# Uniform split of adjacency tiles per chunk, and double-buffered node and x block loads in a graph layer with layer norm

A Trainium2 kernel in raw Bass, reviewed for correctness before it was run.

## The reference

~~~python
import numpy as np
import jax
import jax.numpy as jnp
def _softmax(x, axis=-1):
    return jax.nn.softmax(x, axis=axis)
def _gelu(x):
    return jax.nn.gelu(x, approximate=True)
def _silu(x):
    return jax.nn.silu(x)
def _sigmoid(x):
    return jax.nn.sigmoid(x)
def _layernorm(x, axis=-1, eps=1e-05):
    m = jnp.mean(x, axis=axis, keepdims=True)
    v = jnp.var(x, axis=axis, keepdims=True)
    return (x - m) / jnp.sqrt(v + eps)
def _scatter_add(tgt, idx, src, axis=0):
    return tgt.at[idx].add(src)
def _segment_sum(src, seg, n):
    return jax.ops.segment_sum(src, seg, n)
kernel_name = 'mk_adj_resnorm_d1_adj_r2_32e0d1'
def setup_inputs(seed: int=0):
    np.random.seed(seed)
    _w = jnp.asarray
    def _rec_inputs():
        import jax
        import jax.numpy as jnp
        _gk = jax.random.key(seed)
        x = -8.776e-05 + 1 * jax.random.normal(jax.random.fold_in(_gk, 1), (8192, 128), jnp.float32)
        _a = jax.random.bernoulli(jax.random.fold_in(_gk, 2), 0.000244141, (8192, 8192))
        _a = jnp.logical_or(_a, jnp.eye(8192, dtype=bool))
        _af = _a.astype(jnp.float32)
        _af = _af * jax.random.uniform(jax.random.fold_in(_gk, 3), (8192, 8192), jnp.float32, 0.05, 1)
        adj = _af
        return (x, adj)
    x, adj = _rec_inputs()
    def _L0_gnn_setup():
        import jax, jax.numpy as jnp
        import numpy as np
        N = 10000
        D = 128
        F = 128
        K = F // 8
        key = jax.random.key(seed)
        k1, k2, k3, k4, k5 = jax.random.split(key, 5)
        h = jax.random.normal(k1, (N, D), dtype=jnp.float32)
        adj = jax.random.uniform(k2, (N, N), dtype=jnp.float32)
        W1 = jax.random.normal(k3, (D, K), dtype=jnp.float32) * 0.05
        W2 = jax.random.normal(k4, (K, D, F), dtype=jnp.float32) * 0.05
        b = jax.random.normal(k5, (K, F), dtype=jnp.float32) * 0.05
        return {'h': h, 'adj': adj, 'W1': W1, 'W2': W2, 'b': b}
    _L0_gnn_all = _L0_gnn_setup()
    _L0_gnn_in = {k: v for k, v in _L0_gnn_all.items() if k in ('W1', 'W2', 'b')}
    del _L0_gnn_all
    return {'x': x, 'adj': adj, 'L0_gnn_W1': _L0_gnn_in['W1'], 'L0_gnn_W2': _L0_gnn_in['W2'], 'L0_gnn_b': _L0_gnn_in['b']}
def reference(x, adj, L0_gnn_W1, L0_gnn_W2, L0_gnn_b):
    import jax
    import jax.numpy as jnp
    def _L0_gnn_ref(h, adj, W1, W2, b):
        import jax, jax.numpy as jnp
        import numpy as np
        N = 10000
        D = 128
        F = 128
        K = F // 8
        node = h @ W1
        hw = jnp.einsum('nc,kcf->nkf', h, W2)
        x = jnp.einsum('nk,nkf->nf', node, hw)
        x = adj @ x
        x = x + node @ b
        return jax.nn.relu(x)
    x = _layernorm(x + _L0_gnn_ref(x, adj, L0_gnn_W1, L0_gnn_W2, L0_gnn_b), axis=-1)
    return x
_drawn_inputs = setup_inputs
def setup_inputs(seed=0):
    import zlib
    import numpy as np
    out = dict(_drawn_inputs(seed))
    spreads = {}
    factors = {}
    for name, (base, spread) in spreads.items():
        noise = np.random.default_rng([zlib.crc32(name.encode()), seed]).standard_normal(out[name].shape)
        drawn = base * np.exp(spread * noise) if base else spread * noise
        out[name] = jnp.asarray(drawn.astype(out[name].dtype))
    for name, factor in factors.items():
        out[name] = (out[name] * factor).astype(out[name].dtype)
    return out
~~~

## The kernel before

This version passed the check below.

~~~python
from contextlib import ExitStack
import concourse.bass as bass
from concourse import mybir
F32 = mybir.dt.float32
F32R = mybir.dt.float32r
ALU = mybir.AluOpType
ACT = mybir.ActivationFunctionType
P = 128
SQ = 32
NG = P // SQ
ROWS = 512
RG = ROWS // SQ
QT = ROWS // P
COLS = 1024
GC = COLS // NG
TC = COLS // P
HT = TC // 2
SPLITS = (5, 6, 5, 6, 5, 6, 5, 6)
LO_POOL = (4, 5, 4, 4, 4, 5, 4, 4)
SPLIT = max(SPLITS)
WHOLE = min(SPLITS)
ARING = 4
TRING = 2
SRING = 8
EPS = 1e-05
def graph_norm_kernel(nc, x, adj, W1, W2, b, out):
    N, D = x.shape
    K, _, F = W2.shape
    CH = N // COLS
    NB = N // ROWS
    KB = 512 // F
    KG = K // KB
    ORDER = (0, 2, 1, 3)
    KA = K // 2
    KV = K - KA
    HIS = 1 + (SPLIT > WHOLE)
    LOS = 1 + HIS
    SUMS = 2
    FOLDS = 2
    assert D == P and F == P and N % COLS == 0 and NB % 2 == 0
    LO_DVE = tuple(n - m for n, m in zip(SPLITS, LO_POOL))
    assert KG == len(ORDER) and KA == 8 and len(SPLITS) == CH == len(LO_POOL)
    assert (2 * sum(SPLITS)) % SRING == 0 and CH % ARING == 0 and CH % TRING == 0
    def count(per_chunk, blk, c):
        if c < 0:
            blk, c = blk - 1, c + CH
        return sum(per_chunk) * blk + sum(per_chunk[:c])
    def place(par, c, t):
        return (sum(SPLITS) * par + sum(SPLITS[:c]) + t) % SRING
    adj_v = adj.rearrange("(n r i) (c g j) -> n c g i r j", r=RG, i=SQ, c=CH, g=NG)
    x_cols = x.rearrange("(c g t i) d -> c g i t d", g=NG, t=TC, i=SQ)
    x_rows = x.rearrange("(n q p) d -> n p q d", q=QT, p=P)
    out_rows = out.rearrange("(n q p) d -> n p q d", q=QT, p=P)
    node_dram = nc.dram_tensor("node_transposed", [K, N], F32).ap()
    node_store_v = node_dram.rearrange("k (c g h i) -> c h k g i", g=NG, h=2, i=HT * SQ)
    node_load_v = node_dram.rearrange("k (n i) -> n k i", i=ROWS)
    with ExitStack() as ctx:
        def sem(name):
            return ctx.enter_context(nc.semaphore(name))
        def sb(name, shape, dtype=F32, scope=ctx):
            return scope.enter_context(nc.sbuf_tensor(name, shape, dtype))
        a_ring = sb("a_ring", [P, ARING, RG, GC])
        mix_hi = sb("mix_hi", [P, CH, SPLIT, F], F32R)
        mix_lo = sb("mix_lo", [P, CH, SPLIT, F], F32R)
        mix_f32 = sb("mix_f32", [P, CH, TC - WHOLE, F])
        b_sb = sb("b_sb", [K, F])
        ones = sb("ones", [P, P])
        ident = sb("ident", [P, P])
        eps_sb = sb("eps_sb", [P, 1])
        nodeT = sb("nodeT", [K, 2, NG, HT * SQ])
        node_blk = sb("node_blk", [K, ROWS])
        x_blk = sb("x_blk", [P, QT, D])
        relu_sb = sb("relu_sb", [P, ROWS])
        y_sb = sb("y_sb", [P, QT, F])
        o_sb = sb("o_sb", [P, QT, F])
        stats = sb("stats", [P, QT, 6])
        mv = sb("mv", [P, QT, 2])
        std = sb("std", [P, QT])
        rstd = sb("rstd", [P, QT])
        with ExitStack() as early:
            w2_hi = sb("w2_hi", [P, K, F], F32R, early)
            w2_lo = sb("w2_lo", [P, K, F], F32R, early)
            w1_sb = sb("w1_sb", [P, K], scope=early)
            xc = sb("xc", [P, 2, HT, D], scope=early)
            xT = sb("xT", [P, 2, HT, P], scope=early)
            xT_hi = sb("xT_hi", [P, 2, HT, P], F32R, early)
            xT_lo = sb("xT_lo", [P, 2, HT, P], F32R, early)
            node = sb("node", [P, 2, HT, K], scope=early)
            scaled = sb("scaled", [P, 2, KA, F], scope=early)
            w2_sb = scaled[:].rearrange("p s k f -> p (s k) f")
            folded_sum = sb("folded_sum", [P, 2, 2, F], scope=early)
            part = sb("part", [P, 2, 2, F], scope=early)
            mix_raw = sb("mix_raw", [P, WHOLE, F], scope=early)
        hi_ring = sb("hi_ring", [P, SRING, ROWS], F32R)
        lo_ring = sb("lo_ring", [P, SRING, ROWS], F32R)
        t_ring = [sb(f"t_ring{s}", [P, TC, ROWS]) for s in reversed(range(TRING))][::-1]
        bank = [ctx.enter_context(nc.psum_tensor(f"bank{i}", [P, 512], F32)) for i in range(7)]
        acc = bank[0:2]
        prod = bank[0:4]
        turned_x = bank[4]
        node_ps = bank[5]
        nodeT_ps = bank[6]
        turned_o = bank[6]
        w1_in = sem("w1_in")
        w2_in = sem("w2_in")
        ones_set = sem("ones_set")
        ident_set = sem("ident_set")
        w2_hi_done = sem("w2_hi_done")
        w2_lo_done = sem("w2_lo_done")
        x_in = [sem(f"x_in{h}") for h in range(2)]
        x_turned = sem("x_turned")
        xT_copied = sem("xT_copied")
        xT_hi_done = sem("xT_hi_done")
        xT_lo_done = sem("xT_lo_done")
        node_done = sem("node_done")
        nodeT_copied = sem("nodeT_copied")
        node_copied = sem("node_copied")
        node_stored = [sem(f"node_stored{h}") for h in range(2)]
        prod_done = sem("prod_done")
        scaled_done = sem("scaled_done")
        folded = sem("folded")
        added = sem("added")
        summed = sem("summed")
        mix_lo_done = sem("mix_lo_done")
        mix_hi_done = sem("mix_hi_done")
        a_in = [sem(f"a_in{s}") for s in range(ARING)]
        transposed = sem("transposed")
        hi_done = sem("hi_done")
        lo_pool = sem("lo_pool")
        lo_dve = sem("lo_dve")
        native_used = sem("native_used")
        split_used = sem("split_used")
        node_in = sem("node_in")
        xb_in = sem("xb_in")
        acc_done = sem("acc_done")
        relu_done = sem("relu_done")
        o_turned = sem("o_turned")
        y_done = sem("y_done")
        stats_done = sem("stats_done")
        mv_done = sem("mv_done")
        std_done = sem("std_done")
        rstd_done = sem("rstd_done")
        normed = sem("normed")
        out_stored = sem("out_stored")
        UPC = 2
        def load_adj(eng, blk, c, groups):
            s = c % ARING
            for g in groups:
                eng.dma_start(a_ring[SQ * g:SQ * (g + 1), s], adj_v[blk, c, g]).then_inc(a_in[s], 16)
        def load_x_chunk(eng, c):
            for h in range(2):
                for g in range(NG):
                    eng.dma_start(xc[SQ * g:SQ * (g + 1), h],
                                  x_cols[c, g, :, HT * h:HT * (h + 1), :]).then_inc(x_in[h], 16)
        def next_chunk(blk, c):
            return (blk, c + ARING) if c + ARING < CH else (blk + 1, c + ARING - CH)
        TILES = TC * CH
        block = ctx.enter_context(nc.Block())
        @block.sync
        def _(sp):
            load_x_chunk(sp, 0)
            sp.dma_start(w1_sb[:], W1).then_inc(w1_in, 16)
            sp.dma_start(w2_sb, W2.rearrange("k c f -> c k f")).then_inc(w2_in, 16)
            sp.dma_start(b_sb[:], b).then_inc(w2_in, 16)
            def store_node(c, h):
                sp.wait_ge(nodeT_copied, 2 * c + h + 1)
                sp.dma_start(node_store_v[c, h], nodeT[:, h]).then_inc(node_stored[h], 16)
            def turn_over(c):
                sp.wait_ge(x_turned, 2 * c)
                load_x_chunk(sp, c)
                for h in range(2):
                    store_node(c - 1, h)
            turn_over(1)
            for c in range(ARING):
                load_adj(sp, 0, c, (0, 1))
            with sp.Fori(2, CH) as c:
                turn_over(c)
            for h in range(2):
                store_node(CH - 1, h)
            for h in range(2):
                sp.wait_ge(node_stored[h], 16 * CH)
            def store_out(blk):
                sp.wait_ge(normed, blk + 1)
                sp.dma_start(out_rows[blk], o_sb[:]).then_inc(out_stored, 16)
            def step(blk, par, first, last):
                for c in range(CH):
                    if not (last and c + ARING >= CH):
                        sp.wait_ge(transposed, UPC * (CH * blk + c + 1))
                        load_adj(sp, *next_chunk(blk, c), (0, 1))
                    if c == 4:
                        sp.wait_ge(acc_done, blk)
                        sp.dma_start(node_blk[:], node_load_v[blk]).then_inc(node_in, 16)
                    if c == 6:
                        sp.wait_ge(y_done, blk)
                        sp.dma_start(x_blk[:], x_rows[blk]).then_inc(xb_in, 16)
                    if c == CH - 1 and not (first and par == 0):
                        store_out(blk - 1)
            for par in range(2):
                step(par, par, True, False)
            with sp.Fori(1, NB // 2 - 1) as pair:
                for par in range(2):
                    step(2 * pair + par, par, False, False)
            for par in range(2):
                step(NB - 2 + par, par, False, par == 1)
            store_out(NB - 1)
            sp.wait_ge(out_stored, 16 * NB)
        @block.gpsimd
        def _(pool):
            nc.gpsimd.memset(eps_sb[:], EPS)
            nc.gpsimd.memset(ones[:], 1.0).then_inc(ones_set, 1)
            pool.wait_ge(ones_set, 1)
            nc.gpsimd.affine_select(out=ident[:], in_=ones[:], compare_op=ALU.is_equal, fill=0.0, base=0,
                                    pattern=[[-1, P]], channel_multiplier=1).then_inc(ident_set, 1)
            def lo_of_x(c, h, first):
                u = 2 * c + h
                pool.wait_ge(xT_hi_done, u + 1)
                if not first:
                    pool.wait_ge(prod_done, KG * HT * (u - 1))
                nc.gpsimd.tensor_tensor(xT_lo[:, h], xT[:, h], xT_hi[:, h], ALU.subtract).then_inc(xT_lo_done, 1)
            def fold(c, t, first):
                tile = TC * c + t
                par = t % 2
                sc = scaled[:, par]
                pool.wait_ge(scaled_done, KA * (tile + 1))
                nc.gpsimd.tensor_tensor(sc[:, 0:4], sc[:, 0:4], sc[:, 4:8], ALU.add).then_inc(folded, 1)
                pool.wait_ge(folded, FOLDS * tile + 1)
                if not (first and t < 2):
                    pool.wait_ge(summed, SUMS * (tile - 1))
                nc.gpsimd.tensor_tensor(folded_sum[:, par], sc[:, 0:2], sc[:, 2:4], ALU.add).then_inc(folded, 1)
            def lo_of_mix(c, t0, t1):
                pool.wait_ge(mix_hi_done, HIS * c + 1)
                nc.gpsimd.tensor_tensor(mix_lo[:, c, t0:t1], mix_raw[:, t0:t1], mix_hi[:, c, t0:t1],
                                        ALU.subtract).then_inc(mix_lo_done, 1)
            def lo_of_whole(c):
                pool.wait_ge(mix_hi_done, HIS * (c + 1))
                nc.gpsimd.tensor_tensor(mix_lo[:, c, WHOLE:SPLIT], mix_f32[:, c, 0:SPLIT - WHOLE],
                                        mix_hi[:, c, WHOLE:SPLIT], ALU.subtract).then_inc(mix_lo_done, 1)
            def fold_chunk(c, first, last):
                for t in range(TC):
                    if t % HT == 1 and not (last and t > HT):
                        h = 1 - t // HT
                        lo_of_x(c + t // HT, h, first and h == 1)
                    fold(c, t, first)
                    if t == TC - 2:
                        lo_of_mix(c, 0, 2)
                lo_of_mix(c, 2, WHOLE)
                if SPLIT > WHOLE:
                    lo_of_whole(c)
            lo_of_x(0, 0, True)
            fold_chunk(0, True, False)
            with pool.Fori(1, CH - 1) as c:
                fold_chunk(c, False, False)
            fold_chunk(CH - 1, False, True)
            pool.wait_ge(summed, SUMS * TILES)
            pool.wait_ge(mix_lo_done, LOS * CH)
            def step(blk, par, first):
                for c in range(CH):
                    for t in range(LO_POOL[c]):
                        i = count(SPLITS, blk, c) + t
                        s = place(par, c, t)
                        pool.wait_ge(hi_done, i + 1)
                        if not (first and i < SRING):
                            pool.wait_ge(split_used, i - SRING + 1)
                        nc.gpsimd.tensor_tensor(lo_ring[:, s], t_ring[c % TRING][:, t], hi_ring[:, s],
                                                ALU.subtract).then_inc(lo_pool, 1)
            for par in range(2):
                step(par, par, True)
            with pool.Fori(1, NB // 2) as pair:
                for par in range(2):
                    step(2 * pair + par, par, False)
        @block.scalar
        def _(act):
            def copy_x(c, h, first):
                u = 2 * c + h
                act.wait_ge(x_turned, u + 1)
                if not first:
                    act.wait_ge(prod_done, KG * HT * (u - 1))
                    act.wait_ge(xT_lo_done, u - 1)
                nc.scalar.copy(xT[:, h].rearrange("p t n -> p (t n)"), turned_x[:]).then_inc(xT_copied, 1)
            def hi_of_x(c, h):
                act.wait_ge(xT_copied, 2 * c + h + 1)
                nc.scalar.copy(xT_hi[:, h], xT[:, h]).then_inc(xT_hi_done, 1)
            def copy_node(c, h, first):
                u = 2 * c + h
                act.wait_ge(node_done, u + 1)
                if not first:
                    act.wait_ge(scaled_done, KA * HT * (u - 1))
                    act.wait_ge(added, KV * HT * (u - 1))
                nc.scalar.copy(node[:, h].rearrange("p t k -> p (t k)"),
                               node_ps[:, 0:HT * K]).then_inc(node_copied, 1)
            def copy_nodeT(c, h, first):
                act.wait_ge(node_done, 2 * c + h + 1)
                if not first:
                    act.wait_ge(node_stored[h], 16 * c)
                nc.scalar.copy(nodeT[:, h].rearrange("k g (t i) -> k t g i", t=HT),
                               nodeT_ps[0:K, :].rearrange("k (t g i) -> k t g i", t=HT, g=NG)
                               ).then_inc(nodeT_copied, 1)
            def hi_of_mix(c):
                act.wait_ge(summed, SUMS * (TC * c + WHOLE))
                nc.scalar.copy(mix_hi[:, c, 0:WHOLE], mix_raw[:]).then_inc(mix_hi_done, 1)
            def hi_of_whole(c):
                act.wait_ge(summed, SUMS * (TC * c + SPLIT))
                nc.scalar.copy(mix_hi[:, c, WHOLE:SPLIT], mix_f32[:, c, 0:SPLIT - WHOLE]).then_inc(mix_hi_done, 1)
            def scale_bank(c, t, q, first):
                tile = TC * c + t
                h, par = t // HT, t % 2
                if t % HT == 0:
                    act.wait_ge(node_copied, 2 * c + h + 1)
                if first and t == 0:
                    act.wait_ge(w2_lo_done, KG)
                if not (first and t < 2):
                    act.wait_ge(folded, FOLDS * (tile - 1))
                act.wait_ge(prod_done, KG * tile + ORDER.index(q) + 1)
                for k in range(KB * q, KB * (q + 1)):
                    nc.scalar.activation(scaled[:, par, k], prod[q][:, F * (k % KB):F * (k % KB + 1)],
                                         ACT.Copy, scale=node[:, h, t % HT, k:k + 1]).then_inc(scaled_done, 1)
            def scale_chunk(c, first, last):
                for t in range(TC):
                    scale_bank(c, t, 0, first)
                    h = 1 - t // HT
                    nxt = (c + t // HT, h)
                    more = not (last and h == 0)
                    other = first and h == 1
                    if more and t % HT == 1:
                        hi_of_x(*nxt)
                    if more and t % HT == 2:
                        copy_node(*nxt, other)
                    if more and t % HT == 3:
                        copy_nodeT(*nxt, other)
                    scale_bank(c, t, 1, first)
                    if more and t % HT == 0:
                        copy_x(*nxt, other)
                    if t == WHOLE + 1:
                        hi_of_mix(c)
                    if SPLIT > WHOLE and t == TC - 1:
                        hi_of_whole(c)
            copy_x(0, 0, True)
            hi_of_x(0, 0)
            act.wait_ge(w2_in, 32)
            for q in ORDER:
                nc.scalar.copy(w2_hi[:, KB * q:KB * (q + 1)], w2_sb[:, KB * q:KB * (q + 1)]).then_inc(w2_hi_done, 1)
            copy_node(0, 0, True)
            copy_nodeT(0, 0, True)
            scale_chunk(0, True, False)
            for c in range(ARING):
                load_adj(act, 0, c, (2, 3))
            with act.Fori(1, CH - 1) as c:
                scale_chunk(c, False, False)
            scale_chunk(CH - 1, False, True)
            act.wait_ge(summed, SUMS * TILES)
            act.wait_ge(mix_lo_done, LOS * CH)
            def relu(blk, par):
                act.wait_ge(acc_done, blk + 1)
                act.wait_ge(o_turned, blk)
                nc.scalar.activation(relu_sb[:], acc[par][:], ACT.Relu).then_inc(relu_done, 1)
            def deviation(blk):
                act.wait_ge(mv_done, QT * (blk + 1))
                act.wait_ge(rstd_done, blk)
                nc.scalar.activation(std[:], mv[:, :, 1], ACT.Sqrt, bias=eps_sb[:]).then_inc(std_done, 1)
            def step(blk, par, first, last):
                for c in range(CH):
                    u = CH * blk + c
                    act.wait_ge(transposed, UPC * (u + 1))
                    if not (last and c + ARING >= CH):
                        load_adj(act, *next_chunk(blk, c), (2, 3))
                    for t in range(SPLITS[c]):
                        i = count(SPLITS, blk, c) + t
                        s = place(par, c, t)
                        if not (first and i < SRING):
                            act.wait_ge(split_used, i - SRING + 1)
                        nc.scalar.copy(hi_ring[:, s], t_ring[c % TRING][:, t]).then_inc(hi_done, 1)
                    if c == 1 and not (first and par == 0):
                        relu(blk - 1, 1 - par)
                    if c == 4 and not (first and par == 0):
                        deviation(blk - 1)
            for par in range(2):
                step(par, par, True, False)
            with act.Fori(1, NB // 2 - 1) as pair:
                for par in range(2):
                    step(2 * pair + par, par, False, False)
            for par in range(2):
                step(NB - 2 + par, par, False, par == 1)
            relu(NB - 1, 1)
            deviation(NB - 1)
        @block.vector
        def _(dve):
            def transpose(blk, c, h, first):
                if not (first and c < TRING):
                    if h == 1:
                        dve.wait_ge(hi_done, count(SPLITS, blk, c - TRING + 1))
                        dve.wait_ge(lo_pool, count(LO_POOL, blk, c - TRING + 1))
                        dve.wait_ge(lo_dve, count(LO_DVE, blk, c - TRING + 1))
                    else:
                        dve.wait_ge(native_used, CH * blk + c - TRING + 1)
                tiles = slice(SPLITS[c], TC) if h == 0 else slice(0, SPLITS[c])
                src = a_ring[:, c % ARING].rearrange("p r (t i) -> p t r i", i=SQ)[:, tiles]
                nc.vector.transpose(t_ring[c % TRING][:, tiles].rearrange("p t (r i) -> p t r i", i=SQ), src
                                    ).then_inc(transposed, 1)
            def combine(c, t, first):
                tile = TC * c + t
                h, par = t // HT, t % 2
                if not (first and t < 2):
                    dve.wait_ge(summed, SUMS * (tile - 1))
                for n in range(KV):
                    k = KA + n
                    if k % KB == 0:
                        dve.wait_ge(prod_done, KG * tile + ORDER.index(k // KB) + 1)
                    if not (first and t == 0 and n < 2):
                        dve.wait_ge(added, KV * tile + n - 1)
                    src = prod[k // KB][:, F * (k % KB):F * (k % KB + 1)]
                    factor = node[:, h, t % HT, k:k + 1]
                    dst = part[:, par, n % 2]
                    if n < 2:
                        ins = nc.vector.tensor_scalar(dst, src, factor, None, ALU.mult)
                    else:
                        ins = nc.vector.scalar_tensor_tensor(out=dst, in0=src, scalar=factor, in1=dst,
                                                             op0=ALU.mult, op1=ALU.add)
                    ins.then_inc(added, 1)
                    if not (first and t == 0):
                        last_c, last_t = (c, t - 1) if t else (c - 1, TC - 1)
                        if n == KB - 1:
                            join(last_c, last_t)
                        if n == KB + 1:
                            complete(last_c, last_t)
            def join(c, t):
                tile = TC * c + t
                dve.wait_ge(added, KV * (tile + 1))
                dve.wait_ge(folded, FOLDS * (tile + 1))
                nc.vector.tensor_tensor(part[:, t % 2], part[:, t % 2], folded_sum[:, t % 2],
                                        ALU.add).then_inc(summed, 1)
            def complete(c, t):
                dve.wait_ge(summed, SUMS * (TC * c + t) + 1)
                dst = mix_raw[:, t] if t < WHOLE else mix_f32[:, c, t - WHOLE]
                nc.vector.tensor_tensor(dst, part[:, t % 2, 0], part[:, t % 2, 1], ALU.add).then_inc(summed, 1)
            def combine_chunk(c, first, last):
                for t in range(TC):
                    if t % HT == 0:
                        dve.wait_ge(node_copied, 2 * c + t // HT + 1)
                    if t == 1 and not first:
                        dve.wait_ge(mix_lo_done, LOS * c)
                    combine(c, t, first)
                    if last and t in (2, 5):
                        if t == 2:
                            dve.wait_ge(a_in[0], 16 * NG)
                        transpose(0, 0, t // 3, True)
            for n, q in enumerate(ORDER):
                dve.wait_ge(w2_hi_done, n + 1)
                w = slice(KB * q, KB * (q + 1))
                nc.vector.tensor_tensor(w2_lo[:, w], w2_sb[:, w], w2_hi[:, w], ALU.subtract).then_inc(w2_lo_done, 1)
            combine_chunk(0, True, False)
            with dve.Fori(1, CH - 1) as c:
                combine_chunk(c, False, False)
            combine_chunk(CH - 1, False, True)
            join(CH - 1, TC - 1)
            complete(CH - 1, TC - 1)
            dve.wait_ge(summed, SUMS * TILES)
            dve.wait_ge(mix_lo_done, LOS * CH)
            def lo_parts(blk, par, c, first):
                for t in range(LO_POOL[c], SPLITS[c]):
                    i = count(SPLITS, blk, c) + t
                    s = place(par, c, t)
                    dve.wait_ge(hi_done, i + 1)
                    if not (first and i < SRING):
                        dve.wait_ge(split_used, i - SRING + 1)
                    nc.vector.tensor_tensor(lo_ring[:, s], t_ring[c % TRING][:, t], hi_ring[:, s],
                                            ALU.subtract).then_inc(lo_dve, 1)
            def finish(pair, par, stage):
                blk = 2 * pair + par
                if stage == 0:
                    dve.wait_ge(o_turned, blk + 1)
                    dve.wait_ge(xb_in, 16 * (blk + 1))
                    nc.vector.tensor_tensor(y_sb[:].rearrange("p q f -> p (q f)"), turned_o[:],
                                            x_blk[:].rearrange("p q f -> p (q f)"), ALU.add
                                            ).then_inc(y_done, 1)
                if stage == 1:
                    dve.wait_ge(y_done, blk + 1)
                    for q in range(QT):
                        nc.vector.bn_stats(stats[:, q], y_sb[:, q]).then_inc(stats_done, 1)
                if stage == 2:
                    for q in range(QT):
                        nc.vector.bn_aggr(mv[:, q], stats[:, q]).then_inc(mv_done, 1)
                if stage == 3:
                    dve.wait_ge(std_done, blk + 1)
                    nc.vector.reciprocal(rstd[:], std[:]).then_inc(rstd_done, 1)
                if stage == 4:
                    dve.wait_ge(rstd_done, blk + 1)
                    dve.wait_ge(out_stored, 16 * blk)
                    for q in range(QT):
                        ins = nc.vector.tensor_scalar(o_sb[:, q], y_sb[:, q], mv[:, q, 0:1],
                                                      rstd[:, q:q + 1], ALU.subtract, ALU.mult)
                    ins.then_inc(normed, 1)
            def before_variances(blk):
                dve.wait_ge(stats_done, QT * (blk + 1))
                dve.wait_ge(std_done, blk)
            STAGE_AT = {8: 0, 9: 1, 10: 2, 12: 3, 14: 4}
            def step(pair, par, first):
                blk = 2 * pair + par
                for c in range(CH):
                    early = first and c == 0
                    dve.wait_ge(a_in[c % ARING], 16 * NG * (CH // ARING * blk + c // ARING + 1))
                    for h in range(2):
                        stage = STAGE_AT.get(UPC * c + h)
                        if stage == 2 and not first:
                            before_variances(blk - 1)
                        if not early:
                            transpose(blk, c, h, first)
                        if stage is not None and not first:
                            finish(pair - 1 + par, 1 - par, stage)
                    if c:
                        lo_parts(blk, par, c - 1, first)
                    elif not first:
                        lo_parts(blk - 1, 1 - par, CH - 1, False)
            for par in range(2):
                step(0, par, par == 0)
            with dve.Fori(1, NB // 2) as pair:
                for par in range(2):
                    step(pair, par, False)
            lo_parts(NB - 1, 1, CH - 1, False)
            for stage in range(5):
                if stage == 2:
                    before_variances(NB - 1)
                finish(NB // 2 - 1, 1, stage)
        @block.tensor
        def _(pe):
            def turn_x(c, h):
                u = 2 * c + h
                pe.wait_ge(x_in[h], 16 * NG * (c + 1))
                pe.wait_ge(xT_copied, u)
                for t in range(HT):
                    ins = nc.tensor.transpose(turned_x[:, P * t:P * (t + 1)], xc[:, h, t], ident[:])
                ins.then_inc(x_turned, 1)
            def make_node(c, h):
                u = 2 * c + h
                pe.wait_ge(xT_copied, u + 1)
                pe.wait_ge(node_copied, u)
                pe.wait_ge(nodeT_copied, u)
                nc.tensor.matmul(nodeT_ps[0:K, :], w1_sb[:], xT[:, h].rearrange("p t n -> p (t n)"),
                                 start=True, stop=True)
                for t in range(HT):
                    ins = nc.tensor.matmul(node_ps[:, K * t:K * (t + 1)], xT[:, h, t], w1_sb[:],
                                           start=True, stop=True)
                ins.then_inc(node_done, 1)
            def products(c, t, first):
                h = t // HT
                if t % HT == 0:
                    pe.wait_ge(xT_hi_done, 2 * c + h + 1)
                    pe.wait_ge(xT_lo_done, 2 * c + h + 1)
                hi, lo = xT_hi[:, h, t % HT], xT_lo[:, h, t % HT]
                for n, q in enumerate(ORDER):
                    if first and t == 0:
                        pe.wait_ge(w2_lo_done, n + 1)
                    elif q < KG // 2:
                        pe.wait_ge(scaled_done, KA * (TC * c + t - 1) + KB * (q + 1))
                    else:
                        pe.wait_ge(added, KV * (TC * c + t - 1) + KB * (q - KG // 2 + 1))
                    w = slice(KB * q, KB * (q + 1))
                    w_hi = w2_hi[:, w].rearrange("p k f -> p (k f)")
                    w_lo = w2_lo[:, w].rearrange("p k f -> p (k f)")
                    nc.tensor.matmul(prod[q][:], lo, w_hi, start=True, stop=False)
                    nc.tensor.matmul(prod[q][:], hi, w_lo, start=False, stop=False)
                    nc.tensor.matmul(prod[q][:], hi, w_hi, start=False, stop=True).then_inc(prod_done, 1)
            def mix_chunk(c, first, last):
                for t in range(TC):
                    products(c, t, first)
                    h = 1 - t // HT
                    if not (last and h == 0):
                        if t % HT == 0:
                            turn_x(c + t // HT, h)
                        if t % HT == 1:
                            make_node(c + t // HT, h)
            pe.wait_ge(ident_set, 1)
            turn_x(0, 0)
            pe.wait_ge(w1_in, 16)
            make_node(0, 0)
            mix_chunk(0, True, False)
            with pe.Fori(1, CH - 1) as c:
                mix_chunk(c, False, False)
            mix_chunk(CH - 1, False, True)
            pe.wait_ge(summed, SUMS * TILES)
            pe.wait_ge(mix_lo_done, LOS * CH)
            def turn_result(blk):
                pe.wait_ge(relu_done, blk + 1)
                pe.wait_ge(y_done, blk)
                for q in range(QT):
                    ins = nc.tensor.transpose(turned_o[:, P * q:P * (q + 1)], relu_sb[:, P * q:P * (q + 1)],
                                              ident[:])
                ins.then_inc(o_turned, 1)
            def step(pair, par, first):
                blk = 2 * pair + par
                if not first:
                    pe.wait_ge(relu_done, blk - 1)
                sums = acc[par][:]
                for c in range(CH):
                    u = CH * blk + c
                    pe.wait_ge(transposed, UPC * u + 1)
                    for t in range(SPLITS[c], TC):
                        ins = nc.tensor.matmul(sums, mix_f32[:, c, t - WHOLE], t_ring[c % TRING][:, t],
                                               start=(c == 0 and t == SPLITS[c]), stop=False)
                    ins.then_inc(native_used, 1)
                    for t in range(SPLITS[c]):
                        s = place(par, c, t)
                        pe.wait_ge(hi_done, count(SPLITS, blk, c) + t + 1)
                        if t < LO_POOL[c]:
                            pe.wait_ge(lo_pool, count(LO_POOL, blk, c) + t + 1)
                        else:
                            pe.wait_ge(lo_dve, count(LO_DVE, blk, c) + t - LO_POOL[c] + 1)
                        nc.tensor.matmul(sums, mix_lo[:, c, t], hi_ring[:, s], start=False, stop=False)
                        nc.tensor.matmul(sums, mix_hi[:, c, t], lo_ring[:, s], start=False, stop=False)
                        nc.tensor.matmul(sums, mix_hi[:, c, t], hi_ring[:, s], start=False, stop=False
                                         ).then_inc(split_used, 1)
                    if c == 1 and not (first and par == 0):
                        turn_result(blk - 1)
                pe.wait_ge(node_in, 16 * (blk + 1))
                nc.tensor.matmul(sums, b_sb[:], node_blk[:], start=False, stop=True
                                 ).then_inc(acc_done, 1)
            for par in range(2):
                step(0, par, True)
            with pe.Fori(1, NB // 2) as pair:
                for par in range(2):
                    step(pair, par, False)
            turn_result(NB - 1)
def kernel(x, adj, L0_gnn_W1, L0_gnn_W2, L0_gnn_b):
    import numpy as np
    import concourse.bacc as bacc
    from concourse.bass_utils import run_bass_kernel_spmd
    nc = bacc.Bacc("TRN2", target_bir_lowering=False, num_devices=1)
    arrays = {"x": x, "adj": adj, "W1": L0_gnn_W1, "W2": L0_gnn_W2, "b": L0_gnn_b}
    arrays = {name: np.ascontiguousarray(a) for name, a in arrays.items()}
    ins = [nc.dram_tensor(name, a.shape, mybir.dt.from_np(a.dtype), kind="ExternalInput").ap()
           for name, a in arrays.items()]
    out = nc.dram_tensor("out", x.shape, F32, kind="ExternalOutput").ap()
    graph_norm_kernel(nc, *ins, out)
    return run_bass_kernel_spmd(nc, [arrays], core_ids=[0]).results[0]["out"]
~~~

## The change

Every 1024-column chunk now sends five of its eight transposed tiles through the hi/lo float32r path and three through native float32 matmuls, in place of the alternating five and six. Pool makes four of the low parts and Vector makes the fifth, so ring slots and semaphore targets become plain multiples of the chunk number. The node and x blocks used at the end of each row block get two buffers with one semaphore each. The sync engine can then fetch them early in the block instead of waiting for the previous block to release them.

~~~diff
--- before.py
+++ after.py
@@ -14,12 +14,11 @@
 COLS = 1024
 GC = COLS // NG
 TC = COLS // P
 HT = TC // 2
-SPLITS = (5, 6, 5, 6, 5, 6, 5, 6)
-LO_POOL = (4, 5, 4, 4, 4, 5, 4, 4)
-SPLIT = max(SPLITS)
-WHOLE = min(SPLITS)
+SPLIT = 5
+LOP = 4
+NATIVE = TC - SPLIT
 ARING = 4
 TRING = 2
 SRING = 8
 EPS = 1e-05
@@ -32,22 +31,13 @@
     KG = K // KB
     ORDER = (0, 2, 1, 3)
     KA = K // 2
     KV = K - KA
-    HIS = 1 + (SPLIT > WHOLE)
-    LOS = 1 + HIS
     SUMS = 2
     FOLDS = 2
     assert D == P and F == P and N % COLS == 0 and NB % 2 == 0
-    LO_DVE = tuple(n - m for n, m in zip(SPLITS, LO_POOL))
-    assert KG == len(ORDER) and KA == 8 and len(SPLITS) == CH == len(LO_POOL)
-    assert (2 * sum(SPLITS)) % SRING == 0 and CH % ARING == 0 and CH % TRING == 0
-    def count(per_chunk, blk, c):
-        if c < 0:
-            blk, c = blk - 1, c + CH
-        return sum(per_chunk) * blk + sum(per_chunk[:c])
-    def place(par, c, t):
-        return (sum(SPLITS) * par + sum(SPLITS[:c]) + t) % SRING
+    assert KG == len(ORDER) and KA == 8 and LOP == SPLIT - 1
+    assert (SPLIT * CH) % SRING == 0 and CH % ARING == 0 and CH % TRING == 0
     adj_v = adj.rearrange("(n r i) (c g j) -> n c g i r j", r=RG, i=SQ, c=CH, g=NG)
     x_cols = x.rearrange("(c g t i) d -> c g i t d", g=NG, t=TC, i=SQ)
     x_rows = x.rearrange("(n q p) d -> n p q d", q=QT, p=P)
     out_rows = out.rearrange("(n q p) d -> n p q d", q=QT, p=P)
@@ -61,16 +51,16 @@
             return scope.enter_context(nc.sbuf_tensor(name, shape, dtype))
         a_ring = sb("a_ring", [P, ARING, RG, GC])
         mix_hi = sb("mix_hi", [P, CH, SPLIT, F], F32R)
         mix_lo = sb("mix_lo", [P, CH, SPLIT, F], F32R)
-        mix_f32 = sb("mix_f32", [P, CH, TC - WHOLE, F])
+        mix_f32 = sb("mix_f32", [P, CH, NATIVE, F])
         b_sb = sb("b_sb", [K, F])
         ones = sb("ones", [P, P])
         ident = sb("ident", [P, P])
         eps_sb = sb("eps_sb", [P, 1])
         nodeT = sb("nodeT", [K, 2, NG, HT * SQ])
-        node_blk = sb("node_blk", [K, ROWS])
-        x_blk = sb("x_blk", [P, QT, D])
+        node_blk = sb("node_blk", [K, 2, ROWS])
+        x_blk = sb("x_blk", [P, 2, QT, D])
         relu_sb = sb("relu_sb", [P, ROWS])
         y_sb = sb("y_sb", [P, QT, F])
         o_sb = sb("o_sb", [P, QT, F])
         stats = sb("stats", [P, QT, 6])
@@ -89,9 +79,9 @@
             scaled = sb("scaled", [P, 2, KA, F], scope=early)
             w2_sb = scaled[:].rearrange("p s k f -> p (s k) f")
             folded_sum = sb("folded_sum", [P, 2, 2, F], scope=early)
             part = sb("part", [P, 2, 2, F], scope=early)
-            mix_raw = sb("mix_raw", [P, WHOLE, F], scope=early)
+            mix_raw = sb("mix_raw", [P, SPLIT, F], scope=early)
         hi_ring = sb("hi_ring", [P, SRING, ROWS], F32R)
         lo_ring = sb("lo_ring", [P, SRING, ROWS], F32R)
         t_ring = [sb(f"t_ring{s}", [P, TC, ROWS]) for s in reversed(range(TRING))][::-1]
         bank = [ctx.enter_context(nc.psum_tensor(f"bank{i}", [P, 512], F32)) for i in range(7)]
@@ -129,10 +119,10 @@
         lo_pool = sem("lo_pool")
         lo_dve = sem("lo_dve")
         native_used = sem("native_used")
         split_used = sem("split_used")
-        node_in = sem("node_in")
-        xb_in = sem("xb_in")
+        node_in = [sem(f"node_in{s}") for s in range(2)]
+        xb_in = [sem(f"xb_in{s}") for s in range(2)]
         acc_done = sem("acc_done")
         relu_done = sem("relu_done")
         o_turned = sem("o_turned")
         y_done = sem("y_done")
@@ -186,14 +176,16 @@
                 for c in range(CH):
                     if not (last and c + ARING >= CH):
                         sp.wait_ge(transposed, UPC * (CH * blk + c + 1))
                         load_adj(sp, *next_chunk(blk, c), (0, 1))
-                    if c == 4:
-                        sp.wait_ge(acc_done, blk)
-                        sp.dma_start(node_blk[:], node_load_v[blk]).then_inc(node_in, 16)
-                    if c == 6:
-                        sp.wait_ge(y_done, blk)
-                        sp.dma_start(x_blk[:], x_rows[blk]).then_inc(xb_in, 16)
+                    if c == 0:
+                        if not first:
+                            sp.wait_ge(acc_done, blk - 1)
+                        sp.dma_start(node_blk[:, par], node_load_v[blk]).then_inc(node_in[par], 16)
+                    if c == 3:
+                        if not first:
+                            sp.wait_ge(y_done, blk - 1)
+                        sp.dma_start(x_blk[:, par], x_rows[blk]).then_inc(xb_in[par], 16)
                     if c == CH - 1 and not (first and par == 0):
                         store_out(blk - 1)
             for par in range(2):
                 step(par, par, True, False)
@@ -227,48 +219,41 @@
                 if not (first and t < 2):
                     pool.wait_ge(summed, SUMS * (tile - 1))
                 nc.gpsimd.tensor_tensor(folded_sum[:, par], sc[:, 0:2], sc[:, 2:4], ALU.add).then_inc(folded, 1)
             def lo_of_mix(c, t0, t1):
-                pool.wait_ge(mix_hi_done, HIS * c + 1)
+                pool.wait_ge(mix_hi_done, c + 1)
                 nc.gpsimd.tensor_tensor(mix_lo[:, c, t0:t1], mix_raw[:, t0:t1], mix_hi[:, c, t0:t1],
                                         ALU.subtract).then_inc(mix_lo_done, 1)
-            def lo_of_whole(c):
-                pool.wait_ge(mix_hi_done, HIS * (c + 1))
-                nc.gpsimd.tensor_tensor(mix_lo[:, c, WHOLE:SPLIT], mix_f32[:, c, 0:SPLIT - WHOLE],
-                                        mix_hi[:, c, WHOLE:SPLIT], ALU.subtract).then_inc(mix_lo_done, 1)
             def fold_chunk(c, first, last):
                 for t in range(TC):
                     if t % HT == 1 and not (last and t > HT):
                         h = 1 - t // HT
                         lo_of_x(c + t // HT, h, first and h == 1)
                     fold(c, t, first)
                     if t == TC - 2:
                         lo_of_mix(c, 0, 2)
-                lo_of_mix(c, 2, WHOLE)
-                if SPLIT > WHOLE:
-                    lo_of_whole(c)
+                lo_of_mix(c, 2, SPLIT)
             lo_of_x(0, 0, True)
             fold_chunk(0, True, False)
             with pool.Fori(1, CH - 1) as c:
                 fold_chunk(c, False, False)
             fold_chunk(CH - 1, False, True)
             pool.wait_ge(summed, SUMS * TILES)
-            pool.wait_ge(mix_lo_done, LOS * CH)
-            def step(blk, par, first):
+            pool.wait_ge(mix_lo_done, 2 * CH)
+            def step(blk):
                 for c in range(CH):
-                    for t in range(LO_POOL[c]):
-                        i = count(SPLITS, blk, c) + t
-                        s = place(par, c, t)
+                    for t in range(LOP):
+                        u = CH * blk + c
+                        i = SPLIT * u + t
+                        s = (SPLIT * c + t) % SRING
                         pool.wait_ge(hi_done, i + 1)
-                        if not (first and i < SRING):
+                        if not (isinstance(i, int) and i < SRING):
                             pool.wait_ge(split_used, i - SRING + 1)
                         nc.gpsimd.tensor_tensor(lo_ring[:, s], t_ring[c % TRING][:, t], hi_ring[:, s],
                                                 ALU.subtract).then_inc(lo_pool, 1)
-            for par in range(2):
-                step(par, par, True)
-            with pool.Fori(1, NB // 2) as pair:
-                for par in range(2):
-                    step(2 * pair + par, par, False)
+            step(0)
+            with pool.Fori(1, NB) as blk:
+                step(blk)
         @block.scalar
         def _(act):
             def copy_x(c, h, first):
                 u = 2 * c + h
@@ -295,13 +280,10 @@
                 nc.scalar.copy(nodeT[:, h].rearrange("k g (t i) -> k t g i", t=HT),
                                nodeT_ps[0:K, :].rearrange("k (t g i) -> k t g i", t=HT, g=NG)
                                ).then_inc(nodeT_copied, 1)
             def hi_of_mix(c):
-                act.wait_ge(summed, SUMS * (TC * c + WHOLE))
-                nc.scalar.copy(mix_hi[:, c, 0:WHOLE], mix_raw[:]).then_inc(mix_hi_done, 1)
-            def hi_of_whole(c):
                 act.wait_ge(summed, SUMS * (TC * c + SPLIT))
-                nc.scalar.copy(mix_hi[:, c, WHOLE:SPLIT], mix_f32[:, c, 0:SPLIT - WHOLE]).then_inc(mix_hi_done, 1)
+                nc.scalar.copy(mix_hi[:, c], mix_raw[:]).then_inc(mix_hi_done, 1)
             def scale_bank(c, t, q, first):
                 tile = TC * c + t
                 h, par = t // HT, t % 2
                 if t % HT == 0:
@@ -329,12 +311,10 @@
                         copy_nodeT(*nxt, other)
                     scale_bank(c, t, 1, first)
                     if more and t % HT == 0:
                         copy_x(*nxt, other)
-                    if t == WHOLE + 1:
+                    if t == SPLIT + 1:
                         hi_of_mix(c)
-                    if SPLIT > WHOLE and t == TC - 1:
-                        hi_of_whole(c)
             copy_x(0, 0, True)
             hi_of_x(0, 0)
             act.wait_ge(w2_in, 32)
             for q in ORDER:
@@ -347,9 +327,9 @@
             with act.Fori(1, CH - 1) as c:
                 scale_chunk(c, False, False)
             scale_chunk(CH - 1, False, True)
             act.wait_ge(summed, SUMS * TILES)
-            act.wait_ge(mix_lo_done, LOS * CH)
+            act.wait_ge(mix_lo_done, 2 * CH)
             def relu(blk, par):
                 act.wait_ge(acc_done, blk + 1)
                 act.wait_ge(o_turned, blk)
                 nc.scalar.activation(relu_sb[:], acc[par][:], ACT.Relu).then_inc(relu_done, 1)
@@ -362,12 +342,12 @@
                     u = CH * blk + c
                     act.wait_ge(transposed, UPC * (u + 1))
                     if not (last and c + ARING >= CH):
                         load_adj(act, *next_chunk(blk, c), (2, 3))
-                    for t in range(SPLITS[c]):
-                        i = count(SPLITS, blk, c) + t
-                        s = place(par, c, t)
-                        if not (first and i < SRING):
+                    for t in range(SPLIT):
+                        i = SPLIT * u + t
+                        s = (SPLIT * c + t) % SRING
+                        if not (isinstance(i, int) and i < SRING):
                             act.wait_ge(split_used, i - SRING + 1)
                         nc.scalar.copy(hi_ring[:, s], t_ring[c % TRING][:, t]).then_inc(hi_done, 1)
                     if c == 1 and not (first and par == 0):
                         relu(blk - 1, 1 - par)
@@ -383,17 +363,17 @@
             relu(NB - 1, 1)
             deviation(NB - 1)
         @block.vector
         def _(dve):
-            def transpose(blk, c, h, first):
-                if not (first and c < TRING):
+            def transpose(u, c, h):
+                if not (isinstance(u, int) and u < TRING):
                     if h == 1:
-                        dve.wait_ge(hi_done, count(SPLITS, blk, c - TRING + 1))
-                        dve.wait_ge(lo_pool, count(LO_POOL, blk, c - TRING + 1))
-                        dve.wait_ge(lo_dve, count(LO_DVE, blk, c - TRING + 1))
+                        dve.wait_ge(hi_done, SPLIT * (u - TRING + 1))
+                        dve.wait_ge(lo_pool, LOP * (u - TRING + 1))
+                        dve.wait_ge(lo_dve, u - TRING + 1)
                     else:
-                        dve.wait_ge(native_used, CH * blk + c - TRING + 1)
-                tiles = slice(SPLITS[c], TC) if h == 0 else slice(0, SPLITS[c])
+                        dve.wait_ge(native_used, u - TRING + 1)
+                tiles = slice(SPLIT, TC) if h == 0 else slice(0, SPLIT)
                 src = a_ring[:, c % ARING].rearrange("p r (t i) -> p t r i", i=SQ)[:, tiles]
                 nc.vector.transpose(t_ring[c % TRING][:, tiles].rearrange("p t (r i) -> p t r i", i=SQ), src
                                     ).then_inc(transposed, 1)
             def combine(c, t, first):
@@ -429,21 +409,21 @@
                 nc.vector.tensor_tensor(part[:, t % 2], part[:, t % 2], folded_sum[:, t % 2],
                                         ALU.add).then_inc(summed, 1)
             def complete(c, t):
                 dve.wait_ge(summed, SUMS * (TC * c + t) + 1)
-                dst = mix_raw[:, t] if t < WHOLE else mix_f32[:, c, t - WHOLE]
+                dst = mix_raw[:, t] if t < SPLIT else mix_f32[:, c, t - SPLIT]
                 nc.vector.tensor_tensor(dst, part[:, t % 2, 0], part[:, t % 2, 1], ALU.add).then_inc(summed, 1)
             def combine_chunk(c, first, last):
                 for t in range(TC):
                     if t % HT == 0:
                         dve.wait_ge(node_copied, 2 * c + t // HT + 1)
                     if t == 1 and not first:
-                        dve.wait_ge(mix_lo_done, LOS * c)
+                        dve.wait_ge(mix_lo_done, 2 * c)
                     combine(c, t, first)
                     if last and t in (2, 5):
                         if t == 2:
                             dve.wait_ge(a_in[0], 16 * NG)
-                        transpose(0, 0, t // 3, True)
+                        transpose(0, 0, t // 3)
             for n, q in enumerate(ORDER):
                 dve.wait_ge(w2_hi_done, n + 1)
                 w = slice(KB * q, KB * (q + 1))
                 nc.vector.tensor_tensor(w2_lo[:, w], w2_sb[:, w], w2_hi[:, w], ALU.subtract).then_inc(w2_lo_done, 1)
@@ -453,25 +433,24 @@
             combine_chunk(CH - 1, False, True)
             join(CH - 1, TC - 1)
             complete(CH - 1, TC - 1)
             dve.wait_ge(summed, SUMS * TILES)
-            dve.wait_ge(mix_lo_done, LOS * CH)
-            def lo_parts(blk, par, c, first):
-                for t in range(LO_POOL[c], SPLITS[c]):
-                    i = count(SPLITS, blk, c) + t
-                    s = place(par, c, t)
-                    dve.wait_ge(hi_done, i + 1)
-                    if not (first and i < SRING):
-                        dve.wait_ge(split_used, i - SRING + 1)
-                    nc.vector.tensor_tensor(lo_ring[:, s], t_ring[c % TRING][:, t], hi_ring[:, s],
-                                            ALU.subtract).then_inc(lo_dve, 1)
+            dve.wait_ge(mix_lo_done, 2 * CH)
+            def lo_part(u, c):
+                i = SPLIT * u + LOP
+                s = (SPLIT * c + LOP) % SRING
+                dve.wait_ge(hi_done, i + 1)
+                if not (isinstance(i, int) and i < SRING):
+                    dve.wait_ge(split_used, i - SRING + 1)
+                nc.vector.tensor_tensor(lo_ring[:, s], t_ring[c % TRING][:, LOP], hi_ring[:, s],
+                                        ALU.subtract).then_inc(lo_dve, 1)
             def finish(pair, par, stage):
                 blk = 2 * pair + par
                 if stage == 0:
                     dve.wait_ge(o_turned, blk + 1)
-                    dve.wait_ge(xb_in, 16 * (blk + 1))
+                    dve.wait_ge(xb_in[par], 16 * (pair + 1))
                     nc.vector.tensor_tensor(y_sb[:].rearrange("p q f -> p (q f)"), turned_o[:],
-                                            x_blk[:].rearrange("p q f -> p (q f)"), ALU.add
+                                            x_blk[:, par].rearrange("p q f -> p (q f)"), ALU.add
                                             ).then_inc(y_done, 1)
                 if stage == 1:
                     dve.wait_ge(y_done, blk + 1)
                     for q in range(QT):
@@ -495,28 +474,27 @@
             STAGE_AT = {8: 0, 9: 1, 10: 2, 12: 3, 14: 4}
             def step(pair, par, first):
                 blk = 2 * pair + par
                 for c in range(CH):
+                    u = CH * blk + c
                     early = first and c == 0
                     dve.wait_ge(a_in[c % ARING], 16 * NG * (CH // ARING * blk + c // ARING + 1))
                     for h in range(2):
                         stage = STAGE_AT.get(UPC * c + h)
                         if stage == 2 and not first:
                             before_variances(blk - 1)
                         if not early:
-                            transpose(blk, c, h, first)
+                            transpose(u, c, h)
                         if stage is not None and not first:
                             finish(pair - 1 + par, 1 - par, stage)
-                    if c:
-                        lo_parts(blk, par, c - 1, first)
-                    elif not first:
-                        lo_parts(blk - 1, 1 - par, CH - 1, False)
+                    if not (first and c == 0):
+                        lo_part(u - 1, (c - 1) % CH)
             for par in range(2):
                 step(0, par, par == 0)
             with dve.Fori(1, NB // 2) as pair:
                 for par in range(2):
                     step(pair, par, False)
-            lo_parts(NB - 1, 1, CH - 1, False)
+            lo_part(NB * CH - 1, CH - 1)
             for stage in range(5):
                 if stage == 2:
                     before_variances(NB - 1)
                 finish(NB // 2 - 1, 1, stage)
@@ -576,9 +554,9 @@
             with pe.Fori(1, CH - 1) as c:
                 mix_chunk(c, False, False)
             mix_chunk(CH - 1, False, True)
             pe.wait_ge(summed, SUMS * TILES)
-            pe.wait_ge(mix_lo_done, LOS * CH)
+            pe.wait_ge(mix_lo_done, 2 * CH)
             def turn_result(blk):
                 pe.wait_ge(relu_done, blk + 1)
                 pe.wait_ge(y_done, blk)
                 for q in range(QT):
@@ -592,27 +570,27 @@
                 sums = acc[par][:]
                 for c in range(CH):
                     u = CH * blk + c
                     pe.wait_ge(transposed, UPC * u + 1)
-                    for t in range(SPLITS[c], TC):
-                        ins = nc.tensor.matmul(sums, mix_f32[:, c, t - WHOLE], t_ring[c % TRING][:, t],
-                                               start=(c == 0 and t == SPLITS[c]), stop=False)
+                    for t in range(SPLIT, TC):
+                        ins = nc.tensor.matmul(sums, mix_f32[:, c, t - SPLIT], t_ring[c % TRING][:, t],
+                                               start=(c == 0 and t == SPLIT), stop=False)
                     ins.then_inc(native_used, 1)
-                    for t in range(SPLITS[c]):
-                        s = place(par, c, t)
-                        pe.wait_ge(hi_done, count(SPLITS, blk, c) + t + 1)
-                        if t < LO_POOL[c]:
-                            pe.wait_ge(lo_pool, count(LO_POOL, blk, c) + t + 1)
+                    for t in range(SPLIT):
+                        s = (SPLIT * c + t) % SRING
+                        pe.wait_ge(hi_done, SPLIT * u + t + 1)
+                        if t < LOP:
+                            pe.wait_ge(lo_pool, LOP * u + t + 1)
                         else:
-                            pe.wait_ge(lo_dve, count(LO_DVE, blk, c) + t - LO_POOL[c] + 1)
+                            pe.wait_ge(lo_dve, u + 1)
                         nc.tensor.matmul(sums, mix_lo[:, c, t], hi_ring[:, s], start=False, stop=False)
                         nc.tensor.matmul(sums, mix_hi[:, c, t], lo_ring[:, s], start=False, stop=False)
                         nc.tensor.matmul(sums, mix_hi[:, c, t], hi_ring[:, s], start=False, stop=False
                                          ).then_inc(split_used, 1)
                     if c == 1 and not (first and par == 0):
                         turn_result(blk - 1)
-                pe.wait_ge(node_in, 16 * (blk + 1))
-                nc.tensor.matmul(sums, b_sb[:], node_blk[:], start=False, stop=True
+                pe.wait_ge(node_in[par], 16 * (pair + 1))
+                nc.tensor.matmul(sums, b_sb[:], node_blk[:, par], start=False, stop=True
                                  ).then_inc(acc_done, 1)
             for par in range(2):
                 step(0, par, True)
             with pe.Fori(1, NB // 2) as pair:
~~~

## The check

The check is the build for the chip, then a run in the instruction-level simulator with its race detector on. The run must end, and the outputs must be finite and agree with the reference within bounds. The ways it can end:

A. it passes
B. a data race: two accesses to the same memory (SBUF, PSUM or DRAM) that nothing orders, a PSUM bank conflict among them
C. a semaphore race: a wait that different increments can meet, or an increment or clear that is not ordered with a wait and can change what the wait sees
D. deadlock or hang: instructions wait on each other for ever, whether the build finds the cycle, the simulator stops, or the run times out
E. NaN or inf turns up in an output or on the way
F. wrong values: finite, but they differ from the reference by more than the check allows
G. a read of memory that was never written or still holds another tile's data, or an access out of bounds
H. the build refuses the kernel: no space, an operand or instruction that the hardware rules do not allow, or a check of the builder such as low-precision accumulation
I. the chip stops the program with an error

## The review, before the run

**Double-buffered loads (new ordering, least trust).**
- `node_blk[:, par]` is written by the SP DMA for block `blk`. Its last reader is PE's closing matmul of `blk-2`, which raises `acc_done` to `blk-1`. SP waits `acc_done, blk - 1`, which is exactly that value. Blocks 0 and 1 skip the wait, and their halves have no earlier reader.
- `x_blk[:, par]` is last read by stage 0 of `blk-2`, which brings `y_done` to `blk-1`. SP waits for the same number.
- `node_in[par]` gets 16 per pair and PE waits `16 * (pair + 1)`. The next increment on that semaphore is issued only after PE has passed the previous wait, so two loads never share a count. `xb_in[par]` follows the same argument through `y_done`.
- `finish(pair - 1 + par, 1 - par, stage)` gives (pair-1, 1) for par 0 and (pair, 0) for par 1, so the parity matches the buffer. The tail `finish(NB // 2 - 1, 1, ...)` needs `xb_in[1]` at 128, and there are eight odd blocks.
- SP cannot stall. At c=0 it has already seen `transposed >= 2*(8*blk+1)`. The h=0 transpose there needed `native_used >= 8*blk-1`, so PE is already in block `blk-1`. At c=3 the matching stage 0 ran one block earlier.
- `node_dram` is read only after both `node_stored` waits.

**Split rings.**
- The tile number is i = 5u+t and the slot is `(SPLIT * c + t) % SRING`. One block adds 40, which is 0 mod 8, so the static slots hold across loop trips.
- ACT, Pool and DVE wait `split_used >= i-7`, so PE has finished tile i-8. PE itself waited for that tile's low part, which also covers the Pool and DVE reads of `hi_ring`.
- `isinstance(i, int) and i < SRING` drops the wait only for i < 8. Pool's loop starts at block 1, where the smallest target is 33.

**t_ring reuse.**
- Before chunk u overwrites chunk u-2, h=1 waits `hi_done >= 5(u-1)`, `lo_pool >= 4(u-1)` and `lo_dve >= u-1`. These are full counts at 5, 4 and 1 per chunk. h=0 waits `native_used >= u-1`.
- `lo_part(u - 1, (c - 1) % CH)` at c=0 uses c=7, slot 39%8=7, and i=40·blk-1 is also 7 mod 8. The last chunk is handled by `lo_part(NB * CH - 1, CH - 1)`.

**Progress.**
- `lo_part(u-1)` needs `hi_done` 5u. ACT's last copy there needs `split_used >= 5u-8`, which is tile 1 of chunk u-2, and that tile needs only Pool.
- PE's fifth tile of chunk u-2 needs `lo_dve` u-1, raised one step earlier.
- ACT's `relu` at c=1 and `deviation` at c=4 depend on DVE steps 0 and 5. Neither step depends on ACT going further.

**Mix phase.**
- `mix_lo_done` rises twice per chunk, for 0:2 and 2:5. The waits `2 * c` and `2 * CH` match.
- `mix_hi_done` rises once per chunk, against `c + 1`.
- `mix_raw` is rewritten only after DVE's `2 * c` wait. Pool's low parts followed ACT's copy, so both readers are covered.
- All eight tiles have a home: five in `mix_raw`, three in `mix_f32` at `t - SPLIT`.

**Space and overlay.**
- `mix_hi` and `mix_lo` shrink by 4 KiB each, and the two block buffers grow by 2 KiB each. The total is about 204,500 bytes per partition, under the roughly 208 KiB usable according to the Trainium skill's SBUF page.
- The early tensors take 48,192 bytes and `t_ring[0]` starts 49,152 past the same base. The two transposes made during the last mix chunk still miss live data.

**Accumulation, shapes and numerics.**
- `start` is set only at c=0, t=5, the first matmul of each bank's group, and `acc[par]` is guarded by `relu_done >= blk-1`.
- `x_blk[:, par]` flattens to 512 contiguous values, and `node_blk[:, par]` is [16, 512].
- More tiles go through native float32, so error should not grow.
- No removed name (`WHOLE`, `SPLITS`, `HIS`, `LOS`, `count`, `place`) remains in use.

The place that deserves the least trust is the `blk - 1` waits in SP's `step`, and their numbers close.

Chances: A 93%, B 2%, C 1%, D 1%, E 0.5%, F 1%, G 0.5%, H 1%, I 0%.

Forecast: A

## The result

The version passed the check.

## Why

The run passed, and the orderings in the code account for that.

**Node and x buffers.** `node_blk[:, par]` is refilled by the DMA for block `blk`. Its last reader is PE's closing matmul of block `blk-2`, which brings `acc_done` to `blk-1`, the value SP waits for with `sp.wait_ge(acc_done, blk - 1)`. For `x_blk[:, par]`, stage 0 of block `blk-2` brings `y_done` to `blk-1`, and SP waits for that. Blocks 0 and 1 skip the waits, since nothing has read their halves.

These waits are also met as soon as they are reached. At c = 0 SP has seen `transposed` at 2(8·blk + 1). The h = 0 transpose behind that count waited for `native_used` 8·blk − 1, so PE was already past block `blk-2`. At c = 3 DVE is in block `blk`, while stage 0 of `blk-2` ran at c = 4 of `blk-1`.

One small slip would have mattered, and one choice keeps the argument simple:
- With one half kept and `blk - 1` as the target, the load could overwrite a block that PE or Vector had yet to read.
- One `node_in` for both halves would need another argument that loads for `blk` and `blk+1` cannot fill each other's count. With `node_in[par]` and `pe.wait_ge(node_in[par], 16 * (pair + 1))`, the next load on the same semaphore needs `acc_done` from after that wait. `xb_in[par]` is protected the same way by `y_done`.

**Ring slots.** Five tiles over eight chunks make 40 per block, and 40 mod 8 is 0, so `(SPLIT * c + t) % SRING` is right in every block. This is what lets Pool loop with `pool.Fori(1, NB)` instead of over pairs. The old split summed to 44, and 44 mod 8 is 4, so a one-block loop over that split would have put every other block four slots off. Reuse waits for `split_used` of i − 7, which means tile i − 8 is finished. PE waited for that tile's low part, so the Pool or Vector read of `hi_ring` is covered too.

**Carrying the Vector tile across blocks.** `lo_part(u - 1, (c - 1) % CH)` at c = 0 uses chunk 7 and slot 39 mod 8 = 7. Its tile number 40·blk − 1 is also 7 mod 8. An unwrapped c − 1 would have computed slot (−5 + 4) mod 8 = 7 as well, and −1 mod 2 picks the same `t_ring` half as 7 mod 2, so the wrap itself changes nothing there; `u` still has to be the running number. The closing `lo_part(NB * CH - 1, CH - 1)` supplies the last count PE needs.

**`t_ring` reuse.** The h = 1 transpose waits for 5, 4 and 1 increments per chunk on `hi_done`, `lo_pool` and `lo_dve`, and h = 0 waits for `native_used`. The slices in `transpose` match the readers: PE reads tiles 5 to 7, the split path tiles 0 to 4.

**Mix phase.** `mix_lo_done` now rises twice per chunk and every wait uses 2. A leftover 3 at the end would have waited for 24 where only 16 come, and hung.

**Overlay.** The early tensors sum to 48,192 bytes and, if tensors are packed in the order they are allocated, `t_ring[0]` starts 49,152 past the same base, so the two early transposes miss live data by 960 bytes. The change leaves this gap as it was, because `mix_raw` held five tiles before as well.

The evidence gives only a pass. It does not show the error margin or the run time, and none of the slips above was run.

## On a chip

The pass does not show how float32r products round on silicon, or that the `Sqrt` table's error stays harmless; the Trainium skill's ScalarE page advises measuring sqrt where precision matters. Whether earlier loads and fewer split tiles save time on a chip is not shown either. The ordering itself rests on the semaphore waits and each engine's program order in the code, not on simulator timing.

## The review in hindsight

The review was right. The deciding step was to take each reused buffer, find the increment raised by its last reader and compare it with the new wait: "Its last reader is PE's closing matmul of `blk-2`, which raises `acc_done` to `blk-1`." It then checked that two loads can never share a count on one semaphore, which is the risk that double buffering brings. The 40 mod 8 count closed Pool's change from a paired loop to a single-block loop.

One judgement was off. It gave the least trust to the `blk - 1` waits, although its own paragraph "SP cannot stall" shows that `transposed` already implies them. Another place to check was the separate semaphore per half. The 960 bytes between the early tensors and `t_ring[0]` are a small margin, but one that the change does not alter. The review covered both, though it did not call the second one narrow. It also did not say that the old sum of 44 was the reason for the pair loop, which would have explained why the new loop form is legal.

## What to carry to other kernels

When a single buffer becomes two, check three things together: the wait names the reader two rounds back, each half has its own DMA semaphore, and the consumer's count runs per half. The Trainium skill's DMA page asks for one semaphore per in-flight slot, because completions of two transfers can fill one count. When a per-step count changes, recompute the total per loop trip modulo the ring size, and every wait that multiplies the old count.
